# A change to a kernel

A Trainium2 kernel in Tile for eight cores. Each change is traced through the code before it is run; then its result is given, and at the end why.

## The inputs

From the reference program:

~~~python
kernel_name = 'mk_flamingo_gated_d1_seqx_r4_15d10f'
~~~

The reference program's inputs, by name, type and shape, before any split over the cores:

~~~text
x: bfloat16 [8, 100, 1024]
ctx_4096: bfloat16 [8, 361, 1024]
g_xattn: bfloat16 [1]
g_ffn: bfloat16 [1]
L0_xattn_Wq: bfloat16 [1024, 4096]
L0_xattn_Wk: bfloat16 [1024, 1024]
L0_xattn_Wv: bfloat16 [1024, 1024]
L0_xattn_Wo: bfloat16 [4096, 1024]
L0_xattn_q_norm_w: bfloat16 [128]
L0_xattn_k_norm_w: bfloat16 [128]
L0_ffn_router_w: bfloat16 [8, 1024]
L0_ffn_router_b: bfloat16 [8]
L0_ffn_A: bfloat16 [8, 16, 1024]
L0_ffn_Bm: bfloat16 [8, 1024, 16]
~~~

## The kernel

This version passes the check below.

~~~python
import math
from concourse import bass, mybir
from concourse.libnrt import (
    PhysicalAddress,
    get_dma_mask_from_physical,
    logical_to_physical_core_id,
)
BF = mybir.dt.bfloat16
F32 = mybir.dt.float32
ALU = mybir.AluOpType
AF = mybir.ActivationFunctionType
NQ = 100
NC_ = 361
NKV = NC_ + NQ
D = 1024
KT = 8
CTX = [(0, 128), (128, 128), (256, 105)]
TOK = [(0, 128), (128, 128), (256, 128), (384, 77)]
CH = 8
def input_shard_spec():
    ax = ("core_a", "core_b", "hbm")
    return {"x": (ax, None, None), "ctx_4096": (ax, None, None)}
def kernel(tc, ins, outs):
    nc = tc.nc
    x = ins["x"]
    ctx = ins["ctx_4096"]
    wq_d, wk_d, wv_d, wo_d = (ins["L0_xattn_W" + c] for c in "qkvo")
    out = outs[0]
    PSUM = bass.MemoryType.PSUM
    mm = nc.tensor.matmul
    from contextlib import ExitStack
    with ExitStack() as es:
        cst = es.enter_context(tc.tile_pool(name="cst", bufs=1))
        wrk = es.enter_context(tc.tile_pool(name="wrk", bufs=2))
        wp = es.enter_context(tc.tile_pool(name="wp", bufs=12))
        ps = es.enter_context(tc.tile_pool(name="ps", bufs=8, space=PSUM))
        def pt(shape, dt=F32, name="pt"):
            return ps.tile(shape, dt, tag="ps", name=name)
        ctx_sb = cst.tile([128, 3, D], BF, name="ctx_sb")
        x_sb = cst.tile([NQ, D], BF, name="x_sb")
        def wtile(name):
            return wp.tile([128, 4096], BF, tag="w", name=name)
        wk_r = wk_d[:, :].rearrange("(k p) n -> p k n", p=128)
        wv_r = wv_d[:, :].rearrange("(k p) n -> p k n", p=128)
        wq_r = wq_d[:, :].rearrange("(k p) n -> p k n", p=128)
        wo_r = wo_d[:, :].rearrange("(g j p) n -> g p j n", g=8, j=4)
        wk, wv, wq, wo = [], [], [], []
        for h in range(2):
            wk.append(wtile(f"wk{h}")[:].rearrange("p (k n) -> p k n", k=KT))
        def load_wk(eng, h, a, b):
            eng.dma_start(wk[h][:, a:b], wk_r[:, a:b, h * 512 : h * 512 + 512])
        for t, (s, n) in enumerate(CTX):
            (nc.scalar if t == 1 else nc.sync).dma_start(ctx_sb[:n, t], ctx[0, s : s + n, :])
        load_wk(nc.scalar, 0, 0, 2)
        nc.sync.dma_start(x_sb[:], x[0])
        nc.scalar.preload_act_table_set("natural_log_exp_and_others")
        load_wk(nc.sync, 0, 2, 4)
        load_wk(nc.sync, 0, 4, 8)
        load_wk(nc.sync, 1, 0, 4)
        load_wk(nc.sync, 1, 4, 8)
        ones = cst.tile([128, 128], BF, name="ones")
        nc.vector.memset(ones[:], 1.0)
        ident = cst.tile([128, 128], BF, name="ident")
        nc.gpsimd.affine_select(
            out=ident[:], in_=ones[:], compare_op=ALU.is_equal, fill=0.0, base=0,
            pattern=[[-1, 128]], channel_multiplier=1,
        )
        epst = cst.tile([128, 2], F32, name="epst")
        nc.vector.memset(epst[:, 0:1], 1e-5)
        nc.vector.memset(epst[:, 1:2], 128e-6)
        qw = cst.tile([128, 1], BF, name="qw")
        kw = cst.tile([128, 1], BF, name="kw")
        gg = cst.tile([1, 2], BF, name="gg")
        rb = cst.tile([1, 8], BF, name="rb")
        nc.gpsimd.dma_start(qw[:], ins["L0_xattn_q_norm_w"][:].rearrange("(p o) -> p o", o=1))
        nc.gpsimd.dma_start(kw[:], ins["L0_xattn_k_norm_w"][:].rearrange("(p o) -> p o", o=1))
        nc.gpsimd.dma_start(gg[:, 0:1], ins["g_xattn"][:].rearrange("(p o) -> p o", o=1))
        nc.gpsimd.dma_start(gg[:, 1:2], ins["g_ffn"][:].rearrange("(p o) -> p o", o=1))
        nc.gpsimd.dma_start(rb[:], ins["L0_ffn_router_b"][:].rearrange("(p o) -> p o", p=1))
        for h in range(2):
            w = wtile(f"wv{h}")[:].rearrange("p (k n) -> p k n", k=KT)
            for a in range(0, KT, 4):
                nc.sync.dma_start(w[:, a : a + 4], wv_r[:, a : a + 4, h * 512 : h * 512 + 512])
            wv.append(w)
        a_sb = cst.tile([128, D], BF, name="a_sb")
        r_sb = cst.tile([8, D], BF, name="r_sb")
        bm_sb = cst.tile([128, 8, 128], BF, name="bm_sb")
        for g in range(8):
            w = wtile(f"wq{g}")[:].rearrange("p (k n) -> p k n", k=KT)
            nc.sync.dma_start(w, wq_r[:, :, g * 512 : g * 512 + 512])
            wq.append(w)
            if g == 1:
                nc.sync.dma_start(a_sb[:], ins["L0_ffn_A"][:, :, :].rearrange("e r d -> (e r) d"))
                nc.sync.dma_start(r_sb[:], ins["L0_ffn_router_w"][:, :])
                nc.sync.dma_start(bm_sb[:], ins["L0_ffn_Bm"][:, :, :].rearrange("e (p t) r -> p e (t r)", p=128))
        for g in range(8):
            w = wtile(f"wo{g}")[:].rearrange("p (j n) -> p j n", j=4)
            nc.sync.dma_start(w, wo_r[g])
            wo.append(w)
        def rsqrt(dst, src, n, which, scale=1.0):
            tmp = wrk.tile([n] + list(src.shape[1:]), F32, name=f"rt{which}_{src.free_size()}")
            nc.scalar.activation(tmp[:], src, AF.Ln, bias=epst[:n, which : which + 1], scale=scale)
            nc.scalar.activation(dst, tmp[:], AF.Exp, scale=-0.5)
        def row_stats(src, n, nm):
            st = wrk.tile([n, 2, 6], F32, name="st" + nm)
            for h in range(2):
                nc.vector.bn_stats(st[:, h], src[:n, h * 512 : h * 512 + 512])
            mv = wrk.tile([n, 2], F32, name="mv" + nm)
            nc.vector.bn_aggr(mv[:], st[:].rearrange("p a b -> p (a b)"))
            return mv
        region = tc.manual_schedule(engines={
            mybir.EngineType.PE, mybir.EngineType.Activation, mybir.EngineType.DVE,
        })
        es.enter_context(region)
        kvT = cst.tile([128, KT, NKV], BF, name="kvT")
        def tr_block(src, n, col0):
            for hh in range(2):
                p = pt([128, 4, 128], BF, name="tp")
                for k in range(4):
                    kk = hh * 4 + k
                    nc.tensor.transpose(p[:, k, :n], src[:n, kk * 128 : kk * 128 + 128], ident[:n, :n])
                dst = kvT[:, hh * 4 : hh * 4 + 4, col0 : col0 + n]
                if hh == 0:
                    nc.vector.tensor_copy(dst, p[:, :, :n])
                else:
                    nc.scalar.copy(dst, p[:, :, :n])
        for t, (s, n) in enumerate(CTX):
            tr_block(ctx_sb[:, t], n, s)
        mv = row_stats(x_sb, NQ, "x")
        rs = wrk.tile([NQ, 1], F32, name="rs")
        rsqrt(rs[:], mv[:, 1:2], NQ, 0)
        xn = cst.tile([128, D], BF, tag="xnac", name="xn")
        nc.vector.tensor_scalar(xn[:NQ], x_sb[:], mv[:, 0:1], rs[:], ALU.subtract, ALU.mult)
        KTt = cst.tile([128, 8, NKV], BF, name="KTt")
        ksc = cst.tile([128, 4, 8], F32, name="ksc")
        ksqO = cst.tile([128, 8 * NKV + 56], BF, tag="ksqO", name="ksq")
        nc.vector.memset(ksqO[:, 8 * NKV :], 0.0)
        ksq = ksqO[:, : 8 * NKV].rearrange("p (h t) -> p h t", h=8)
        wqk = cst.tile([128, 1], F32, name="wqk")
        def kmm(pk, hb, k, lo, hi, first, last):
            for h in range(4):
                mm(pk[h][:, lo:hi], wk[hb][:, k, h * 128 : h * 128 + 128], kvT[:, k, lo:hi], start=first, stop=last)
        def kevac(pk, hb):
            for h in range(4):
                hh = hb * 4 + h
                nc.scalar.activation(ksq[:, hh], pk[h][:], AF.Square)
            for h in range(4):
                hh = hb * 4 + h
                nc.vector.tensor_scalar(KTt[:, hh], pk[h][:], wqk[:], None, ALU.mult)
        pk = [pt([128, NKV], name="pk") for _ in range(4)]
        for k in range(KT):
            kmm(pk, 0, k, 0, NC_, k == 0, False)
            if k == 5:
                tr_block(xn, NQ, NC_)
                nc.vector.tensor_scalar(wqk[:], qw[:], kw[:], math.sqrt(128.0), ALU.mult, ALU.mult)
        for k in range(KT):
            kmm(pk, 0, k, NC_, NKV, False, k == KT - 1)
        kevac(pk, 0)
        pk = [pt([128, NKV], name="pk") for _ in range(4)]
        for k in range(KT):
            kmm(pk, 1, k, 0, NKV, k == 0, k == KT - 1)
        kevac(pk, 1)
        V = cst.tile([128, 4, D], BF, name="V")
        def vproj(t):
            s, n = TOK[t]
            pv = [pt([128, 512], name="pvp") for _ in range(2)]
            for h in range(2):
                for k in range(KT):
                    mm(pv[h][:n], kvT[:, k, s : s + n], wv[h][:, k, :], start=(k == 0), stop=(k == KT - 1))
            nc.vector.tensor_copy(V[:n, t, 0:512], pv[0][:n])
            nc.scalar.copy(V[:n, t, 512:1024], pv[1][:n])
        xnT = lambda k: kvT[:, k, NC_:NKV]
        Qn = cst.tile([128, 8, 400], BF, name="Qn")
        tg = cst.tile([128, 2], F32, name="tg")
        qb = {}
        qsq = {}
        rq = {}
        def qproj(g, eng):
            pq = pt([128, 400], name="pq")
            for j in range(4):
                for k in range(KT):
                    mm(pq[:, j * NQ : j * NQ + NQ], wq[g][:, k, j * 128 : j * 128 + 128], xnT(k), start=(k == 0), stop=(k == KT - 1))
            qb[g] = wrk.tile([128, 400], BF, name="qb", bufs=3)
            if eng is nc.vector:
                nc.vector.tensor_copy(qb[g][:], pq[:])
            else:
                nc.scalar.copy(qb[g][:], pq[:])
        def qsquare(g):
            qsq[g] = wrk.tile([128, 400], BF, name="qsq")
            nc.vector.tensor_tensor(qsq[g][:], qb[g][:], qb[g][:], ALU.mult)
        pss = {}
        def qss(g):
            pss[g] = pt([128, 400], name="pss")
            mm(pss[g][:], ones[:], qsq[g][:], start=True, stop=True)
        def qrs(g):
            rq[g] = wrk.tile([128, 400], BF, name="rq")
            rsqrt(rq[g][:], pss[g][:], 128, 1)
        def qmul(g):
            nc.vector.tensor_tensor(Qn[:, g], qb[g][:], rq[g][:], ALU.mult)
        def small_consts():
            te = cst.tile([1, 2], F32, name="te")
            tgf = cst.tile([1, 2], F32, name="tgf")
            nc.scalar.activation(te[:], gg[:], AF.Exp, scale=2.0)
            nc.vector.tensor_scalar(te[:], te[:], 1.0, None, ALU.add)
            nc.vector.reciprocal(te[:], te[:])
            nc.vector.tensor_scalar(tgf[:], te[:], -2.0, 1.0, ALU.mult, ALU.add)
            ones_f = cst.tile([1, 128], F32, name="ones_f")
            nc.vector.memset(ones_f[:], 1.0)
            pg = pt([128, 2], name="pg")
            mm(pg[:], ones_f[:], tgf[:], start=True, stop=True)
            nc.vector.tensor_copy(tg[:], pg[:])
        vproj(0)
        kss = pt([128, 4, 8], name="kss")
        for t, (s, n) in enumerate(TOK):
            for hh in range(8):
                o = hh * NKV + s
                mm(kss[:, t, hh : hh + 1], ksqO[:, o : o + 128], ones[:, 0:1], start=True, stop=True)
        rsqrt(ksc[:], kss[:], 128, 1)
        vproj(1)
        small_consts()
        AR = cst.tile([128, KT, 138], BF, name="AR")
        nc.gpsimd.memset(AR[:, :, 136:138], 1.0 / D)
        BT = cst.tile([128, D], BF, name="BT")
        bmr = cst.tile([128, 8, 128], BF, name="bmr")
        rbb = cst.tile([NQ, 8], F32, name="rbb")
        ac = cst.tile([128, D], BF, tag="xnac", name="ac")
        rc = cst.tile([8, D], BF, name="rc")
        def ffn_center():
            for src, n, dst, nm in ((a_sb, 128, ac, "a"), (r_sb, 8, rc, "r")):
                m = row_stats(src, n, nm)
                nc.vector.tensor_scalar(dst[:n], src[:n], m[:, 0:1], None, ALU.subtract)
            for t in range(8):
                nc.gpsimd.tensor_copy(
                    bmr[:, t].rearrange("p (e r) -> p e r", r=16), bm_sb[:, :, t * 16 : t * 16 + 16]
                )
        def ffn_transposes():
            btv = BT[:].rearrange("q (p t) -> q t p", t=8)
            for hh in range(2):
                pa = pt([128, 4, 136], BF, name="pa")
                for k in range(4):
                    kk = hh * 4 + k
                    nc.tensor.transpose(pa[:, k, 0:128], ac[:, kk * 128 : kk * 128 + 128], ident[:])
                    nc.tensor.transpose(pa[:, k, 128:136], rc[:, kk * 128 : kk * 128 + 128], ident[:8, :8])
                nc.vector.tensor_copy(AR[:, hh * 4 : hh * 4 + 4, 0:136], pa[:])
                pb = pt([128, 4, 128], BF, name="pb")
                for k in range(4):
                    nc.tensor.transpose(pb[:, k], bmr[:, hh * 4 + k], ident[:])
                nc.scalar.copy(btv[:, hh * 4 : hh * 4 + 4, :], pb[:])
            pb8 = pt([NQ, 8], name="pb8")
            mm(pb8[:], ones[0:1, :NQ], rb[:], start=True, stop=True)
            nc.vector.tensor_copy(rbb[:], pb8[:])
        qproj(0, nc.scalar)
        qsquare(0)
        ffn_center()
        vproj(2)
        qss(0)
        qrs(0)
        qmul(0)
        qproj(1, nc.scalar)
        qsquare(1)
        ffn_transposes()
        qss(1)
        qrs(1)
        qmul(1)
        vproj(3)
        qproj(2, nc.scalar)
        esum = [cst.tile([128, 432], BF, name=f"esum{i}") for i in range(2)]
        for e in esum:
            nc.gpsimd.memset(e[:, 400:432], 1.0)
        rl = cst.tile([NQ, 8, 4], F32, name="rl")
        O = cst.tile([128, 8 * NKV + 56], BF, tag="ksqO", name="O")[:, :3200].rearrange("p (g n) -> p g n", g=8)
        P = {}
        po, bc, dg, pl, sc_ = {}, {}, {}, {}, {}
        def smm(g):
            sc_[g] = []
            for t, (s, n) in enumerate(TOK):
                p = pt([128, 400], name="sc")
                mm(p[:n], KTt[:, g, s : s + n], Qn[:, g], start=True, stop=True)
                sc_[g].append(p)
        def sexp(g):
            P[g] = []
            for t, (s, n) in enumerate(TOK):
                e = wrk.tile([128, 400], BF, name=f"e{t}")
                nc.scalar.activation(e[:n], sc_[g][t][:n], AF.Exp, scale=ksc[:n, t, g : g + 1])
                P[g].append(e)
        def esum_a(g):
            nc.vector.tensor_tensor(esum[g % 2][:, :400], P[g][0][:], P[g][1][:], ALU.add)
        def esum_b(g):
            n = TOK[3][1]
            nc.vector.tensor_tensor(esum[g % 2][:, :400], esum[g % 2][:, :400], P[g][2][:], ALU.add)
            nc.vector.tensor_tensor(esum[g % 2][:n, :400], esum[g % 2][:n, :400], P[g][3][:n], ALU.add)
        def plmm(g):
            pl[g] = pt([128, 4], name="pl")
            for j in range(4):
                mm(pl[g][:, j : j + 1], esum[g % 2][:, j * NQ : j * NQ + 128], ones[:, 0:1], start=True, stop=True)
        def recip(g):
            nc.vector.reciprocal(rl[:, g], pl[g][:NQ])
            dg[g] = wrk.tile([NQ, 4, NQ], BF, name="dg")
            nc.gpsimd.tensor_tensor(
                dg[g][:], ident[:NQ, :NQ].unsqueeze(1).to_broadcast([NQ, 4, NQ]),
                rl[:, g].unsqueeze(2).to_broadcast([NQ, 4, NQ]), ALU.mult,
            )
        def pvmm(g):
            po[g] = pt([128, 400], name="po")
            for t, (s, n) in enumerate(TOK):
                mm(po[g][:], V[:n, t, g * 128 : g * 128 + 128], P[g][t][:n], start=(t == 0), stop=(t == 3))
        ob = {}
        def obmul(g):
            ob[g] = wrk.tile([128, 400], BF, name="ob")
            nc.vector.tensor_scalar(ob[g][:], po[g][:], tg[:, 0:1], None, ALU.mult)
        def bcmm(g):
            bc[g] = pt([128, 400], name="bc")
            mm(bc[g][:], ones[:NQ, :], dg[g][:].rearrange("p a b -> p (a b)"), start=True, stop=True)
        def onorm(g):
            nc.vector.tensor_tensor(O[:, g], ob[g][:], bc[g][:], ALU.mult)
        HT = NQ // 2
        res = [cst.tile([HT, D], BF, name=f"res{a}") for a in range(2)]
        yT = {}
        def wostart(a):
            yT[a] = pt([128, KT, HT], name="yT")
            for d in range(KT):
                mm(yT[a][:, d], x_sb[:, d * 128 : d * 128 + 128], ident[:NQ, a * HT : a * HT + HT], start=(d == 0), stop=False)
        def womm(a, g):
            for j in range(4):
                for d in range(KT):
                    mm(yT[a][:, d], wo[g][:, j, d * 128 : d * 128 + 128], O[:, g, j * NQ + a * HT : j * NQ + a * HT + HT], start=False, stop=(g == 7 and j == 3 and d == 7))
        for i in range(8):
            smm(i)
            sexp(i)
            if i >= 2:
                onorm(i - 2)
            if i + 2 < 8:
                qsquare(i + 2)
            if i >= 1:
                plmm(i - 1)
                recip(i - 1)
                pvmm(i - 1)
            esum_a(i)
            if i >= 1:
                obmul(i - 1)
            if i + 2 < 8:
                qss(i + 2)
                qrs(i + 2)
            if i + 3 < 8:
                qproj(i + 3, nc.scalar)
            else:
                if i == 5:
                    wostart(0)
                for g in ((0, 1), (2, 3), (4, 5))[i - 5]:
                    womm(0, g)
            esum_b(i)
            if i + 2 < 8:
                qmul(i + 2)
            if i >= 1:
                bcmm(i - 1)
        plmm(7)
        recip(7)
        onorm(6)
        pvmm(7)
        obmul(7)
        womm(0, 6)
        bcmm(7)
        onorm(7)
        wostart(1)
        womm(1, 0)
        womm(0, 7)
        hwT = [cst.tile([128, 128], BF, name=f"hwT{a}") for a in range(2)]
        yb = [cst.tile([128, 480], BF, name=f"yb{a}") for a in range(2)]
        ysq = [cst.tile([128, 480], BF, name=f"ysq{a}") for a in range(2)]
        for t in hwT:
            nc.gpsimd.memset(t[:], 0.0)
        for t in yb + ysq:
            nc.gpsimd.memset(t[:, 400:480], 0.0)
        class Half:
            def __init__(self, a):
                self.a = a
            def f(self, shape, nm, dt=F32):
                return cst.tile(shape, dt, name=f"{nm}{self.a}")
            def evac(self):
                a = self.a
                v = yT[a][:].rearrange("p k t -> p (k t)")
                nc.vector.tensor_copy(yb[a][:, :400], v)
                nc.scalar.activation(ysq[a][:, :400], v, AF.Square)
            def proj(self):
                a = self.a
                self.pr = pr = pt([128, 10], name="pr")
                self.ph = pt([128, HT], name="ph")
                for k in range(KT):
                    mm(pr[:, 0:9], yb[a][:, k * HT : k * HT + 128], AR[:, k, 128:137], start=(k == 0), stop=False)
                for k in range(KT):
                    mm(pr[:, 9:10], ysq[a][:, k * HT : k * HT + 128], AR[:, k, 137:138], start=False, stop=(k == KT - 1))
                for k in range(KT):
                    mm(self.ph[:], AR[:, k, 0:128], yb[a][:, k * HT : k * HT + HT], start=(k == 0), stop=(k == KT - 1))
                self.pf = [pt([128, 512], name="pf") for _ in range(2)]
                for k in range(KT):
                    mm(self.pf[k // 4][:, (k % 4) * 128 : (k % 4) * 128 + 128], yb[a][:, k * HT : k * HT + 128], ident[:], start=(k % 4 == 0), stop=False)
            def gates(self):
                n = HT
                f = self.f
                pr = self.pr
                raw = f([n, 10], "raw")
                nc.vector.tensor_copy(raw[:], pr[:n])
                nv = f([n, 1], "nv")
                nc.vector.scalar_tensor_tensor(nv[:], raw[:, 8:9], raw[:, 8:9], raw[:, 9:10], ALU.mult, ALU.subtract)
                r2 = f([n, 1], "r2")
                rsqrt(r2[:], nv[:], n, 0, scale=-1.0)
                lg = f([n, 8], "lg")
                nc.vector.scalar_tensor_tensor(lg[:], raw[:, 0:8], r2[:], rbb[:n], ALU.mult, ALU.add)
                mx = f([n, 8], "mx")
                nc.vector.max(mx[:], lg[:])
                dl = f([n, 8], "dl")
                nc.vector.tensor_scalar(dl[:], lg[:], mx[:, 0:1], None, ALU.subtract)
                ei = f([n, 8], "ei")
                nc.scalar.activation(ei[:], dl[:], AF.Exp)
                self.hT = f([128, n], "hT")
                nc.scalar.copy(self.hT[:], self.ph[:])
                sc = f([n, 1], "sc")
                nc.vector.tensor_scalar(sc[:], r2[:], tg[:n, 1:2], 0.5, ALU.mult, ALU.mult)
                gt = f([n, 8], "gt")
                gs = f([n, 1], "gs")
                nc.vector.scalar_tensor_tensor(gt[:], lg[:], mx[:, 1:2], ei[:], ALU.is_ge, ALU.mult, accum_out=gs[:])
                gr = f([n, 1], "gr")
                nc.vector.reciprocal(gr[:], gs[:])
                self.gx = f([n, 8, 16], "gx", BF)
                nc.vector.tensor_scalar(
                    self.gx[:], gt[:].unsqueeze(2).to_broadcast([n, 8, 16]), sc[:], gr[:], ALU.mult, ALU.mult,
                )
            def gtr(self):
                n = HT
                phT = pt([128, n], BF, name="phT")
                nc.tensor.transpose(phT[:], self.gx[:].rearrange("p e r -> p (e r)"), ident[:n, :n])
                nc.vector.tensor_tensor(hwT[self.a][:, :n], self.hT[:], phT[:], ALU.mult)
            def final(self):
                for h in range(2):
                    mm(self.pf[h][:], hwT[self.a][:], BT[:, h * 512 : h * 512 + 512], start=False, stop=True)
                nc.scalar.copy(res[self.a][:, 0:512], self.pf[0][:HT])
                nc.vector.tensor_copy(res[self.a][:, 512:1024], self.pf[1][:HT])
        h0, h1 = Half(0), Half(1)
        h0.evac()
        womm(1, 1)
        h0.proj()
        h0.gates()
        for g in (2, 3, 4, 5):
            womm(1, g)
        h0.gtr()
        womm(1, 6)
        h0.final()
        womm(1, 7)
        h1.evac()
        h1.proj()
        h1.gates()
        h1.gtr()
        h1.final()
        gath = cst.tile([NQ, CH, D], BF, name="gath")
        POOL, SP = mybir.EngineType.Pool, mybir.EngineType.SP
        with tc.collective(replica_groups=[list(range(CH))], shared_outs=[gath[:]], sems=2) as cc:
            for arm in tc.SwitchCoreId([POOL, SP], n=512):
                me = arm.logical % CH
                base = arm.logical - me
                phys = lambda r: logical_to_physical_core_id(base + r, arm.node_id_4, trn_type="TRN2")
                dst = phys(0)
                if me == 0:
                    cc.wait_entry_barrier(synchronizes=[])
                    cnt = sum(get_dma_mask_from_physical(phys(r), dst).bit_count() for r in range(1, CH))
                    for a in range(2):
                        lo, hi = a * HT, a * HT + HT
                        nc.sync.dma_start(out[0, lo:hi], res[a][:])
                        cc.wait_inc(cc.sems[a], cnt, acquire=[gath[lo:hi]])
                        nc.sync.dma_start(out[1:CH, lo:hi].rearrange("b q d -> q b d"), gath[lo:hi, 1:CH, :])
                else:
                    pa = PhysicalAddress.from_phys(dst)
                    for a in range(2):
                        cc.remote_dma(
                            gath[a * HT : a * HT + HT, me, :], res[a][:], remote_sem=cc.sems[a],
                            pid=pa.pnc, routing_id=pa.rid,
                            dma_engine_mask=get_dma_mask_from_physical(arm.pa.phys, dst),
                        )
~~~

## The check

Each version is built for the chip and then run in the instruction-level simulator with its race detector on. The run must end, and the outputs must be finite and agree with the reference within bounds. A version can fail by a data race, a semaphore race, a deadlock, NaN or inf, wrong values, a read of memory that it has not written, or a refusal by the build. The simulator fills memory that was never written with NaN and refuses most reads of bytes that still belong to an earlier tile. Tile gives a tile its slot at its first write; tiles of one tag take their slots in the order in which the code first writes them, while other ready work may be reordered; a deadlock over slots is found when the kernel is built.

## Change 1, to the kernel above

~~~diff
--- before.py
+++ after.py
@@ -68,6 +68,9 @@
         epst = cst.tile([128, 2], F32, name="epst")
         nc.vector.memset(epst[:, 0:1], 1e-5)
         nc.vector.memset(epst[:, 1:2], 128e-6)
+        warm = pt([128, 128], name="warm")
+        for _ in range(20):
+            mm(warm[:], ones[:], ones[:], start=True, stop=True)
         qw = cst.tile([128, 1], BF, name="qw")
         kw = cst.tile([128, 1], BF, name="kw")
         gg = cst.tile([1, 2], BF, name="gg")
@@ -172,6 +175,7 @@
         xnT = lambda k: kvT[:, k, NC_:NKV]
         Qn = cst.tile([128, 8, 400], BF, name="Qn")
         tg = cst.tile([128, 2], F32, name="tg")
+        tgh = cst.tile([128, 1], F32, name="tgh")
         qb = {}
         qsq = {}
         rq = {}
@@ -197,18 +201,20 @@
             rsqrt(rq[g][:], pss[g][:], 128, 1)
         def qmul(g):
             nc.vector.tensor_tensor(Qn[:, g], qb[g][:], rq[g][:], ALU.mult)
-        def small_consts():
-            te = cst.tile([1, 2], F32, name="te")
-            tgf = cst.tile([1, 2], F32, name="tgf")
+        te = cst.tile([1, 2], F32, name="te")
+        tgf = cst.tile([1, 2], F32, name="tgf")
+        ones_f = cst.tile([1, 128], F32, name="ones_f")
+        nc.gpsimd.memset(ones_f[:], 1.0)
+        def tanh_gates():
             nc.scalar.activation(te[:], gg[:], AF.Exp, scale=2.0)
             nc.vector.tensor_scalar(te[:], te[:], 1.0, None, ALU.add)
             nc.vector.reciprocal(te[:], te[:])
             nc.vector.tensor_scalar(tgf[:], te[:], -2.0, 1.0, ALU.mult, ALU.add)
-            ones_f = cst.tile([1, 128], F32, name="ones_f")
-            nc.vector.memset(ones_f[:], 1.0)
+        def spread_gates():
             pg = pt([128, 2], name="pg")
             mm(pg[:], ones_f[:], tgf[:], start=True, stop=True)
             nc.vector.tensor_copy(tg[:], pg[:])
+            nc.vector.tensor_scalar(tgh[:], tg[:, 1:2], 0.5, None, ALU.mult)
         vproj(0)
         kss = pt([128, 4, 8], name="kss")
         for t, (s, n) in enumerate(TOK):
@@ -216,8 +222,9 @@
                 o = hh * NKV + s
                 mm(kss[:, t, hh : hh + 1], ksqO[:, o : o + 128], ones[:, 0:1], start=True, stop=True)
         rsqrt(ksc[:], kss[:], 128, 1)
+        tanh_gates()
         vproj(1)
-        small_consts()
+        spread_gates()
         AR = cst.tile([128, KT, 138], BF, name="AR")
         nc.gpsimd.memset(AR[:, :, 136:138], 1.0 / D)
         BT = cst.tile([128, D], BF, name="BT")
@@ -245,7 +252,7 @@
                 pb = pt([128, 4, 128], BF, name="pb")
                 for k in range(4):
                     nc.tensor.transpose(pb[:, k], bmr[:, hh * 4 + k], ident[:])
-                nc.scalar.copy(btv[:, hh * 4 : hh * 4 + 4, :], pb[:])
+                nc.scalar.mul(btv[:, hh * 4 : hh * 4 + 4, :], pb[:], tgh[:])
             pb8 = pt([NQ, 8], name="pb8")
             mm(pb8[:], ones[0:1, :NQ], rb[:], start=True, stop=True)
             nc.vector.tensor_copy(rbb[:], pb8[:])
@@ -317,13 +324,14 @@
         res = [cst.tile([HT, D], BF, name=f"res{a}") for a in range(2)]
         yT = {}
         def wostart(a):
-            yT[a] = pt([128, KT, HT], name="yT")
+            yT[a] = [pt([128, 4, HT], name="yT") for _ in range(2)]
             for d in range(KT):
-                mm(yT[a][:, d], x_sb[:, d * 128 : d * 128 + 128], ident[:NQ, a * HT : a * HT + HT], start=(d == 0), stop=False)
+                mm(yT[a][d // 4][:, d % 4], x_sb[:, d * 128 : d * 128 + 128], ident[:NQ, a * HT : a * HT + HT], start=(d % 4 == 0), stop=False)
         def womm(a, g):
-            for j in range(4):
-                for d in range(KT):
-                    mm(yT[a][:, d], wo[g][:, j, d * 128 : d * 128 + 128], O[:, g, j * NQ + a * HT : j * NQ + a * HT + HT], start=False, stop=(g == 7 and j == 3 and d == 7))
+            for b in range(2):
+                for j in range(4):
+                    for d in range(4 * b, 4 * b + 4):
+                        mm(yT[a][b][:, d % 4], wo[g][:, j, d * 128 : d * 128 + 128], O[:, g, j * NQ + a * HT : j * NQ + a * HT + HT], start=False, stop=(g == 7 and j == 3 and d % 4 == 3))
         for i in range(8):
             smm(i)
             sexp(i)
@@ -378,63 +386,69 @@
                 return cst.tile(shape, dt, name=f"{nm}{self.a}")
             def evac(self):
                 a = self.a
-                v = yT[a][:].rearrange("p k t -> p (k t)")
-                nc.vector.tensor_copy(yb[a][:, :400], v)
-                nc.scalar.activation(ysq[a][:, :400], v, AF.Square)
+                for b in range(2):
+                    c = slice(b * 4 * HT, (b + 1) * 4 * HT)
+                    nc.vector.tensor_copy(yb[a][:, c], yT[a][b][:].rearrange("p k t -> p (k t)"))
+                    if b == 0:
+                        nc.scalar.activation(ysq[a][:, c], yb[a][:, c], AF.Square)
+                    else:
+                        nc.vector.tensor_tensor(ysq[a][:, c], yb[a][:, c], yb[a][:, c], ALU.mult)
             def proj(self):
                 a = self.a
-                self.pr = pr = pt([128, 10], name="pr")
-                self.ph = pt([128, HT], name="ph")
-                for k in range(KT):
-                    mm(pr[:, 0:9], yb[a][:, k * HT : k * HT + 128], AR[:, k, 128:137], start=(k == 0), stop=False)
-                for k in range(KT):
-                    mm(pr[:, 9:10], ysq[a][:, k * HT : k * HT + 128], AR[:, k, 137:138], start=False, stop=(k == KT - 1))
-                for k in range(KT):
-                    mm(self.ph[:], AR[:, k, 0:128], yb[a][:, k * HT : k * HT + HT], start=(k == 0), stop=(k == KT - 1))
-                self.pf = [pt([128, 512], name="pf") for _ in range(2)]
-                for k in range(KT):
-                    mm(self.pf[k // 4][:, (k % 4) * 128 : (k % 4) * 128 + 128], yb[a][:, k * HT : k * HT + 128], ident[:], start=(k % 4 == 0), stop=False)
+                self.hp = hp = pt([128, HT + 10], name="hp")
+                for k in range(KT):
+                    mm(hp[:, 0:HT], AR[:, k, 0:128], yb[a][:, k * HT : k * HT + HT], start=(k == 0), stop=False)
+                for k in range(KT):
+                    mm(hp[:, HT : HT + 9], yb[a][:, k * HT : k * HT + 128], AR[:, k, 128:137], start=False, stop=False)
+                for k in range(KT):
+                    mm(hp[:, HT + 9 : HT + 10], ysq[a][:, k * HT : k * HT + 128], AR[:, k, 137:138], start=False, stop=(k == KT - 1))
+                self.pf = [pt([128, 256], name="pf") for _ in range(4)]
+                for k in range(KT):
+                    mm(self.pf[k // 2][:, (k % 2) * 128 : (k % 2) * 128 + 128], yb[a][:, k * HT : k * HT + 128], ident[:], start=(k % 2 == 0), stop=False)
             def gates(self):
                 n = HT
                 f = self.f
-                pr = self.pr
-                raw = f([n, 10], "raw")
-                nc.vector.tensor_copy(raw[:], pr[:n])
+                raw = self.hp[:n, HT : HT + 8]
+                mean = self.hp[:n, HT + 8 : HT + 9]
+                msq = self.hp[:n, HT + 9 : HT + 10]
                 nv = f([n, 1], "nv")
-                nc.vector.scalar_tensor_tensor(nv[:], raw[:, 8:9], raw[:, 8:9], raw[:, 9:10], ALU.mult, ALU.subtract)
+                mean_s = f([n, 1], "mean")
+                nc.vector.tensor_copy(mean_s[:], mean)
+                nc.vector.scalar_tensor_tensor(nv[:], mean, mean_s[:], msq, ALU.mult, ALU.subtract)
                 r2 = f([n, 1], "r2")
                 rsqrt(r2[:], nv[:], n, 0, scale=-1.0)
                 lg = f([n, 8], "lg")
-                nc.vector.scalar_tensor_tensor(lg[:], raw[:, 0:8], r2[:], rbb[:n], ALU.mult, ALU.add)
+                nc.vector.scalar_tensor_tensor(lg[:], raw, r2[:], rbb[:n], ALU.mult, ALU.add)
                 mx = f([n, 8], "mx")
                 nc.vector.max(mx[:], lg[:])
                 dl = f([n, 8], "dl")
                 nc.vector.tensor_scalar(dl[:], lg[:], mx[:, 0:1], None, ALU.subtract)
+                self.hT = f([128, n], "hT")
+                nc.scalar.copy(self.hT[:], self.hp[:, 0:HT])
                 ei = f([n, 8], "ei")
                 nc.scalar.activation(ei[:], dl[:], AF.Exp)
-                self.hT = f([128, n], "hT")
-                nc.scalar.copy(self.hT[:], self.ph[:])
-                sc = f([n, 1], "sc")
-                nc.vector.tensor_scalar(sc[:], r2[:], tg[:n, 1:2], 0.5, ALU.mult, ALU.mult)
                 gt = f([n, 8], "gt")
                 gs = f([n, 1], "gs")
                 nc.vector.scalar_tensor_tensor(gt[:], lg[:], mx[:, 1:2], ei[:], ALU.is_ge, ALU.mult, accum_out=gs[:])
+                self.gx = f([n, 8, 16], "gx", BF)
+                nc.scalar.copy(self.gx[:], gt[:].unsqueeze(2).to_broadcast([n, 8, 16]))
                 gr = f([n, 1], "gr")
                 nc.vector.reciprocal(gr[:], gs[:])
-                self.gx = f([n, 8, 16], "gx", BF)
-                nc.vector.tensor_scalar(
-                    self.gx[:], gt[:].unsqueeze(2).to_broadcast([n, 8, 16]), sc[:], gr[:], ALU.mult, ALU.mult,
-                )
+                self.dn = f([n, n], "dn", BF)
+                nc.vector.tensor_scalar(self.dn[:], ident[:n, :n], gr[:], r2[:], ALU.mult, ALU.mult)
             def gtr(self):
                 n = HT
-                phT = pt([128, n], BF, name="phT")
-                nc.tensor.transpose(phT[:], self.gx[:].rearrange("p e r -> p (e r)"), ident[:n, :n])
+                phT = pt([128, n], name="phT")
+                mm(phT[:], self.gx[:].rearrange("p e r -> p (e r)"), self.dn[:], start=True, stop=True)
                 nc.vector.tensor_tensor(hwT[self.a][:, :n], self.hT[:], phT[:], ALU.mult)
             def final(self):
-                for h in range(2):
-                    mm(self.pf[h][:], hwT[self.a][:], BT[:, h * 512 : h * 512 + 512], start=False, stop=True)
-                nc.scalar.copy(res[self.a][:, 0:512], self.pf[0][:HT])
-                nc.vector.tensor_copy(res[self.a][:, 512:1024], self.pf[1][:HT])
+                for h in range(4):
+                    c = slice(h * 256, h * 256 + 256)
+                    mm(self.pf[h][:], hwT[self.a][:], BT[:, c], start=False, stop=True)
+                    if h % 2 == 0:
+                        nc.scalar.copy(res[self.a][:, c], self.pf[h][:HT])
+                    else:
+                        nc.vector.tensor_copy(res[self.a][:, c], self.pf[h][:HT])
         h0, h1 = Half(0), Half(1)
         h0.evac()
         womm(1, 1)
~~~

### Trace

1. The hunks in order.
 - `warm`: a `ps` tile [128,128] F32, with 20 matmuls of `ones`.
 - `tgh`: [128,1] F32.
 - `small_consts` splits into `tanh_gates` and `spread_gates`. `te`, `tgf` and `ones_f` move out, `ones_f` is set on GpSimd, and `tgh` is written.
 - The call order around `vproj(1)` changes.
 - The BT evacuation multiplies by `tgh`.
 - `yT[a]` becomes two `ps` tiles [128,4,50], and `womm` loops over banks.
 - `evac` works per bank, with squares taken from `yb`.
 - `proj`: `pr` and `ph` merge into `hp` [128,60], and `pf` becomes four tiles of 256 columns.
 - `gates` reads `hp` directly, `raw` and `sc` go, `mean_s` and `dn` come.
 - `gtr` becomes a matmul with `dn`.
 - `final` runs four column chunks.

2. `warm`. Is `ones` written before the matmuls read it? `nc.vector.memset(ones[:], 1.0)` precedes them in the text, so a tracked dependency orders them. Every matmul has `start=True`, so each overwrites 128 columns. Nothing reads `warm`, so its slot is released after the last matmul. That closes it.

3. Gates constants. `tanh_gates` writes `te`, then `tgf`, before `spread_gates` multiplies `ones_f[:]` by `tgf[:]`. K=1, M=128, N=2, both operands F32: legal. `tg` is written first, then `tgh = tg[:,1:2]*0.5`. The first reader of `tgh` is `nc.scalar.mul(btv[...], pb[:], tgh[:])` in `ffn_transposes`, which comes later in the text. ScalarE may read PSUM, and it takes a [128,1] pointer scale. Partition q of BT is the (e,r) row, and `tgh` is the same value on every partition, so the factor is right. The writer and name match.

4. `yT` over two banks. For d=0 and d=4 `start` is true, one per tile; d=1..3 and 5..7 find cleared bits and overwrite, as the Trainium skill's PSUM page describes for first_mm. `womm` for b=0 visits d=0..3, for b=1 d=4..7; j=0..3 gives 16 matmuls per bank, the same 32 in all. The last at g=7, j=3, d%4=3 carries `stop`. Order within a bank does not alter the sum beyond rounding.

5. Do the eight `ps` slots run out in a cycle? In loop trip i=5, `wostart(0)` holds two slots until `h0.evac`. In trip 6 `smm(6)` needs four; the remaining users (`po`, `pl`, `bc`) are freed by DVE work that waits only on earlier PE work, for example `onorm(4)` frees `bc[4]`. Six slots therefore come free without a later PE instruction. In the tail `wostart(1)` takes two more, giving four long-lived. `h0.evac` frees yT[0] by DVE copies. Then `h0.proj` has yT[1] (2) + hp (1) + pf (4) = 7, and `gtr` takes phT as the eighth. `h0.final` frees the four `pf` before `h1.proj` asks for five. The count reaches 8 and no more, and each release depends on earlier work only.

6. `evac`. Trip b=0: c = 0:200; b=1: c = 200:400. DVE copies PSUM to `yb`; ScalarE squares `yb` 0:200 and DVE squares 200:400, both from SBUF. Columns 400:480 are zeroed by GpSimd. The largest read is 7*50+128 = 478, below 480. No byte is unwritten.

7. `proj`. `hp` has 60 F32 columns, 240 bytes, in one bank. First group columns 0:50, `start` at k=0 only; the next groups write 50:59 and 59:60 with `start=False` and find clear bits, so k=0 overwrites and k=1..7 add. Output partitions are 128 in every case, so all four quadrants are covered. Each `pf` tile gets `start` at even k, columns 0:128, then 128:256 at odd k. `final` adds `BT[:, h*256:...]` to the same 256 columns: consistent.

8. `gates`, mean and variance. Lines: `mean = self.hp[:n, HT + 8 : HT + 9]`, `msq = self.hp[:n, HT + 9 : HT + 10]`, both PSUM. Then `nc.vector.tensor_copy(mean_s[:], mean)` and `scalar_tensor_tensor(nv[:], mean, mean_s[:], msq, ALU.mult, ALU.subtract)`. The question is which operands are tensors. By the form used throughout (`lg[:]`, with `raw`, `r2[:]`, `rbb[:n]`), argument two is the first tensor, three the pointer scalar, four the second tensor. Here the first tensor is `mean` in PSUM and the second is `msq` in PSUM. `mean_s` only moves the scalar to SBUF, and a pointer scalar does not count against the limit.

9. The Trainium skill's PSUM page states that a VectorE instruction may take at most one tensor input from PSUM, and that with two the chip reads the second as zeros. Before the change both came from `raw` in SBUF, so the removed `tensor_copy(raw[:], pr[:n])` was what kept this legal. With the second operand as zero, nv = mean², and `rsqrt(..., scale=-1.0)` takes Ln(1e-5 − mean²), which is NaN once |mean| exceeds about 0.0032, and otherwise a wrong scale near 316. The instruction is one the hardware rule does not allow; whether the build says so is not in the printed lines.

10. The rest of `gates`. `lg` has one PSUM tensor input (`raw`), with `rbb` in SBUF: legal. ScalarE copies `hp[:,0:50]` while DVE reads the same bank; this is a cross-engine pair within one tensor, which Tile's bank tracking serializes. The new `gx` copy broadcasts 50x8 to 50x16 per expert in SBUF. `dn` = ident * gr * r2, two F32 pointer scalars of one dtype.

11. `gtr`. lhsT `gx` [50,128], rhs `dn` [50,50], output [128,50] F32: column t is gx[t] scaled by gr[t]*r2[t]. Together with the 0.5*tanh gate in BT this reproduces the dropped `sc`. DVE's `hwT` product has one PSUM input, `phT`. Legal.

12. Weighing. Slots, banks, accumulation flags and algebra all close. One fault remains: the `nv` instruction with `mean` and `msq` both in PSUM. It is met on every schedule, already at build as a disallowed operand pair if that is checked there, otherwise as NaN from the logarithm. The forecast is a refusal by the build, with NaN second and a simulator that honours both reads as the residual chance of a pass.

Verdict before the run: the build refuses it (chance of passing: 27 in 100).

### Result

The version was refused by the build.

~~~text
ValueError: I-1635: both tensor inputs of this Vector instruction are in PSUM, and the engine takes the second as zeros. Copy one of them to SBUF first
I-1635 was traced at kernel.py:495
~~~

## Trying a fix

Steps 8 and 9 already found this fault. In I-1635, the two tensor inputs are `mean` and `msq`, both views of `hp` in PSUM, in the `nv` instruction of `gates`; kernel.py:495 is likely its line. The repair can give the first tensor from SBUF, where `mean_s` already holds it.

~~~diff
--- before.py
+++ after.py
@@ -415,5 +415,5 @@
                 mean_s = f([n, 1], "mean")
                 nc.vector.tensor_copy(mean_s[:], mean)
-                nc.vector.scalar_tensor_tensor(nv[:], mean, mean_s[:], msq, ALU.mult, ALU.subtract)
+                nc.vector.scalar_tensor_tensor(nv[:], mean_s[:], mean_s[:], msq, ALU.mult, ALU.subtract)
                 r2 = f([n, 1], "r2")
                 rsqrt(r2[:], nv[:], n, 0, scale=-1.0)
~~~

`mean_s` serves as tensor and pointer scalar, as `raw[:, 8:9]` did before the change, so only `msq` stays in PSUM and the value is still mean² − msq. `lg`, `hwT` and `onorm` each have one PSUM tensor. No tile or slot is added. The refusal came before scheduling, so a slot cycle or a numeric fault could still be hidden, but the count of step 5 peaks at 8 and closes. Chance of passing: 86 in 100.

The patched version passed the check.

The run confirms that the build accepts the patched version and that it passes the check, slot order and values included; it was not run on a chip. The patch cures the fault: the `nv` instruction now reads one tensor from PSUM, `msq`, and `mean_s` serves as first tensor and as scalar. It adds no instruction and no tile, and gives up only the direct read of `mean` as a tensor.

## Why change 1 failed

The deciding rule stands in the Trainium skill's PSUM page: a VectorE instruction may take at most one tensor input from PSUM, and pointer scalars do not count. Before the change, `nc.vector.tensor_copy(raw[:], pr[:n])` protected these lines, since all three operands of the `nv` instruction were columns of `raw` in SBUF.

On a chip. The build refuses this version, so no program exists and nothing reaches a chip.

The trace in hindsight. The forecast was right. Steps 8 and 9 decided it. The count in step 5 holds: `womm(1, 6)` and `womm(1, 7)` keep yT[1] live, so half 0 takes at most 2 + `hp` 1 + `pf` 4 + `phT` 1 = 8. That is an upper bound, since `hp` has had its last read before `gx` and `dn` are ready and `phT` is written. Its list of "the remaining users (`po`, `pl`, `bc`)" in trip 6 is incomplete: the slots of trip 5's `sc` tiles and of `pss[7]` are freed by ScalarE, in `sexp(5)` and `qrs(7)`, and these too wait only on earlier PE work. Step 9 left open whether the build checks the pair; the result settles that it does. Step 12's "otherwise as NaN from the logarithm" is too strong: as step 9 says, a smaller |mean| gives a finite but wrong scale, of 316 or more. The slot order did not show as a failure in the refused build, and the patched version, which adds no `ps` tile, passed.

To carry over. When a change drops a PSUM-to-SBUF copy and feeds slices to a Vector instruction directly, check which operands are tensors and which is the pointer scalar, and count the tensors left in PSUM.
